# A change to a kernel

A Trainium2 kernel in raw Bass. Each change is traced through the code before it is run; then its result is given, and at the end why.

## The inputs

The reference program's inputs, by name, type and shape:

~~~text
x: float32 [3125, 128]
src: int32 [100000]
dst: int32 [100000]
edge_type_8: int32 [100000]
edge_weight1: float32 [100000, 1]
L0_gnn_W1l: float32 [128, 128]
L0_gnn_b1: float32 [128]
L0_gnn_W1r: float32 [128, 128]
L0_gnn_W2l: float32 [128, 128]
L0_gnn_b2: float32 [128]
L0_gnn_W2r: float32 [128, 128]
L1_gnn_q_w0: float32 [128, 128]
L1_gnn_q_b0: float32 [128]
L1_gnn_k_w0: float32 [128, 128]
L1_gnn_k_b0: float32 [128]
L1_gnn_v_w0: float32 [128, 128]
L1_gnn_v_b0: float32 [128]
L1_gnn_s_w0: float32 [128, 128]
L1_gnn_s_b0: float32 [128]
L1_gnn_q_w1: float32 [128, 128]
L1_gnn_q_b1: float32 [128]
L1_gnn_k_w1: float32 [128, 128]
L1_gnn_k_b1: float32 [128]
L1_gnn_v_w1: float32 [128, 128]
L1_gnn_v_b1: float32 [128]
L1_gnn_s_w1: float32 [128, 128]
L1_gnn_s_b1: float32 [128]
L2_gnn_Wq: float32 [128, 128]
L2_gnn_bq: float32 [128]
L2_gnn_Wk: float32 [128, 128]
L2_gnn_bk: float32 [128]
L2_gnn_Wv: float32 [128, 128]
L2_gnn_bv: float32 [128]
L2_gnn_Wo: float32 [128, 128]
L2_gnn_bo: float32 [128]
L2_gnn_edge_bias: float32 [8, 8]
L2_gnn_W1: float32 [128, 128]
L2_gnn_b1: float32 [128]
L2_gnn_W2: float32 [128, 128]
L2_gnn_b2: float32 [128]
L2_gnn_g1: float32 [128]
L2_gnn_be1: float32 [128]
L2_gnn_g2: float32 [128]
L2_gnn_be2: float32 [128]
L3_gnn_W1: float32 [128, 128]
L3_gnn_b1: float32 [128]
L3_gnn_W2: float32 [128, 128]
L3_gnn_b2: float32 [128]
~~~

## The kernel

This version passes the check below. Parts that the changes do not touch are left out, as marked.

~~~python
from contextlib import ExitStack
import concourse.bass as bass
from concourse import mybir
F32 = mybir.dt.float32
BF16 = mybir.dt.bfloat16
F8 = mybir.dt.float8e4
I32 = mybir.dt.int32
U8 = mybir.dt.uint8
ALU = mybir.AluOpType
ACT = mybir.ActivationFunctionType
AX = mybir.AxisListType
P = 128
N = 3125
E = 100000
D = 128
# ... lines 16 to 24 left out
GROUP = 14
GROUPS = 56
RING = 3
OUT = 2
# ... lines 29 to 91 left out
PASSES = len(KINDS)
# ... lines 93 to 104 left out
def in_stages(phase, after=0):
# ... lines 106 to 110 left out
def out_last(phase, after=0):
# ... lines 112 to 116 left out
def ordered(phase, order, after=0):
# ... lines 118 to 136 left out
def gnn_kernel(nc, A):
# ... lines 138 to 144 left out
    with ctx:
# ... lines 146 to 171 left out
        out_att = outs[:, :].rearrange("p (s j w) -> p s j w", s=OUT, j=GROUP)
        work = sb("work", [P, 8192])
# ... lines 174 to 213 left out
        before = sb("before", [P, 1], I32)
        small = sb("small", [P, 16])
        whole = sb("whole", [P, P])
        fenceT = sb("fenceT", [P, P])
        carT = sb("carT", [P, 3, P])
        carE = sb("carE", [P, 2, P])
        tails = sb("tails", [P, 3, D])
        contT = sb("contT", [P, P])
        contF = sb("contF", [P, P])
        head = sb("head", [P, AW])
        head_w = sb("head_w", [P, 3, HEADS])
        deg_sb = sb("deg_sb", [HI, LO])
        end_sb = sb("end_sb", [HI, LO])
        hist_tmp = sb("hist_tmp", [HI, LO])
        hist_pairs = sb("hist_pairs", [PAIR * HI, PAIR * LO])
        info = sb("info", [P, 5, NB])
        last_i = sb("last_i", [P, NB], I32)
        bn_st = sb("bn_st", [P, NB, 6])
        mean_var = sb("mean_var", [P, NB, 2])
        var = sb("var", [P, NB])
        root = sb("root", [P, NB])
        shift = var
        rinv = sb("rinv", [P, NB])
        rden = sb("rden", [P, NB, HEADS])
        UA = sb("UA", [P, 2, 2, HEADS, GROUP + 1])
        MLS = sb("MLS", [P, RING, 2, HEADS, GROUP + 1])
        MS, LS = MLS[:, :, 0, :, :], MLS[:, :, 1, :, :]
        fences = sb("fences", [P, 2, HEADS, GROUP + 1])
        DE = sb("DE", [P, 2, 2, HEADS, GROUP])
        LD = sb("LD", [P, 2, HEADS, GROUP + 1])
        last_rows = arena[0:NP, 0:NB * AW]
        kvq = arena[0:NP, NB * AW:NB * AW + QBUF * PER_BANK * 3 * D].rearrange(
            "p (s i f) -> p s i f", s=QBUF, f=3 * D)
        T1 = outs[:, 0:NB * D].rearrange("p (i f) -> p i f", f=D)
        aT = work[:, 0:NODES]
        T2 = work[:, NB * D:2 * NB * D].rearrange("p (i f) -> p i f", f=D)
        KN = KEEP[:, :].rearrange("p (i f) -> p i f", f=D)
        def node_rows(k):
            if KINDS[k] == SUM:
                return H
            w = AW if KINDS[k] == ATT else D
            return last_rows[:, 0:NB * w].rearrange("p (i f) -> p i f", f=w)
        dstf, bound, rank, column_no, later, equal = (work[:, i * STEPS:(i + 1) * STEPS] for i in range(6))
        rank_i = bound.bitcast(I32)
        column_no_i = later.bitcast(I32)
        part_less_i = rank[:, 0:P].bitcast(I32)
        below = arena[:, 0:SEVERAL * STEPS // 4].bitcast(U8).rearrange("p (a t) -> p a t", a=SEVERAL)
        other_i = arena[:, 7 * STEPS:8 * STEPS].bitcast(I32)
        other = arena[:, 8 * STEPS:9 * STEPS]
        edges_back = arena[:, 0:4 * STEPS].bitcast(I32).rearrange("p (t c) -> p t c", c=4)
        MORE_AT = NB * P + STEPS + GROUP * TYPES * (1 + HEADS)
        bias_flat = bias[:, :, :].rearrange("p t h -> p (t h)")
        brow = bias_flat[0:1, NB * P:NB * P + 17 * D].rearrange("p (i f) -> p i f", f=D)
        ROWS_AT = NB * P + 17 * D
        hot_hi = bias_flat[:, ROWS_AT:ROWS_AT + HEDGES * HI].bitcast(BF16).rearrange(
            "p (b j n e) -> p b j n e", b=2, j=HPAIRS, e=PAIR)
        LOW_AT = NB * P + STEPS
        brow_low = work[0:1, LOW_AT:LOW_AT + LINEAR * D].bitcast(BF16).rearrange("p (a i f) -> p a i f", a=2, f=D)
        brow_rest = work[0:1, LOW_AT + LINEAR * D:LOW_AT + 2 * LINEAR * D].rearrange("p (i f) -> p i f", f=D)
        GD, GS = GROUP * D, (GROUP + 1) * D
# ... lines 274 to 280 stand in the diff
        type_i = work[:, 6 * STEPS:7 * STEPS].bitcast(I32)
        hot_ty = work[:, NB * P + STEPS:NB * P + STEPS + GROUP * TYPES].rearrange("p (j k) -> p j k", k=TYPES)
        bias_k = work[:, NB * P + STEPS + GROUP * TYPES:MORE_AT].rearrange(
            "p (j h k) -> p j h k", k=TYPES, h=HEADS)
        REST_AT = 2 * NB * D + PER_BANK * D
        columns = work[:, LOW_AT + 17 * D + NB * P // 2:LOW_AT + 17 * D + NB * P // 2 + PICKED]
        columns_at = LOW_AT + 17 * D + NB * P // 2 + PICKED
        columns_turned = work[0:PICKED // 2, columns_at:columns_at + 2 * P].rearrange("p (a e) -> p a e", a=2)
        HOT = NB * P // 2
        hot_made = {(u, b): (bias_flat, work)[b][:, u * HOT:(u + 1) * HOT].bitcast(BF16).rearrange(
            "p (i e) -> p i e", e=P) for u in range(MAKE) for b in range(2)}
        hots_made = [flat[:, 0:MAKE * HOT].bitcast(BF16).rearrange("p (u i e) -> p u i e", u=MAKE, e=P)
                     for flat in (bias_flat, work)]
        source_rows = bias_flat[:, MAKE * HOT:MAKE * HOT + 2 * MAKE * P].rearrange("p (b u e) -> p b u e", b=2, u=MAKE)
        picked_rows = bias_flat[:, MAKE * HOT + 2 * MAKE * P:MAKE * HOT + 3 * MAKE * P].rearrange(
            "p (u e) -> p u e", u=MAKE)
        COUNT_AT = NB * SLOTS // 2
        count_sets = [arena[:, 0:COUNT_AT], arena[:, COUNT_AT:2 * COUNT_AT], outs[:, 0:COUNT_AT]]
        MASK_AT = FIRSTS * CELLS // 2
        masks = arena[0:FIRST_P, 0:MASK_AT].bitcast(BF16).rearrange("p (b c) -> p b c", b=FIRSTS)
        RAW_AT = MASK_AT + COPIES * SLICE
        raw = arena[:, MASK_AT:RAW_AT].bitcast(I32).rearrange("p (g e) -> p g e", e=SLICE)
        cell_no_i = arena[:, MASK_AT:MASK_AT + CELLS].bitcast(I32)
        lo_no_i = arena[:, RAW_AT:RAW_AT + P * RUN].bitcast(I32)
        crow = arena[:, RAW_AT:RAW_AT + 2 * 512].rearrange("p (b c) -> p b c", b=2)
        FLAT_AT = RAW_AT + 2 * 512
        flat_codes = arena[:, FLAT_AT:FLAT_AT + 2 * TURNED].bitcast(BF16).rearrange(
            "p (b a g e) -> p b a g e", b=2, a=2, e=SLICE)
        cell_no = outs[:, 0:CELLS]
        HOTS_AT = (P + KEYS) * BATCH // 2
        lo_hot = [outs[:, b * HOTS_AT:b * HOTS_AT + P * BATCH // 2].bitcast(BF16).rearrange(
            "p (h n c) -> p h n c", h=RUNS, c=RUN) for b in range(2)]
        key_hot = [outs[:, b * HOTS_AT + P * BATCH // 2:(b + 1) * HOTS_AT].bitcast(BF16).rearrange(
            "p (h n c) -> p h n c", h=RUNS, c=RUN) for b in range(2)]
        lo_no = outs[:, 2 * HOTS_AT:2 * HOTS_AT + P * RUN // 2].bitcast(BF16).rearrange("p (n c) -> p n c", c=RUN)
        TAB = COPIES * P // 2
        lo_tab = bias_flat[:, 0:TAB].bitcast(BF16)
        key_tab = bias_flat[:, TAB:2 * TAB].bitcast(BF16)
        key_no = bias_flat[:, 2 * TAB:2 * TAB + KEYS * RUN // 2].bitcast(BF16).rearrange("p (n c) -> p n c", c=RUN)
        SAME_AT = 7 * STEPS + 2 * BATCH
        code_i = work[:, SAME_AT:SAME_AT + STEPS].bitcast(I32)
        same = work[:, SAME_AT:SAME_AT + CELLS // 2].bitcast(BF16)
        REL_AT = SAME_AT + CELLS // 2 + 2 * BATCH
        key_no_i = work[:, REL_AT:REL_AT + KEYS * RUN].bitcast(I32)
        rel_i = work[:, REL_AT:REL_AT + TURNED].bitcast(I32).rearrange("p (g e) -> p g e", e=SLICE)
        lo_i = work[:, REL_AT + TURNED:REL_AT + 2 * TURNED].bitcast(I32).rearrange("p (g e) -> p g e", e=SLICE)
        running = [h_flat[:, b * SLOTS:(b + 1) * SLOTS].rearrange("p (r c) -> p r c", r=WIN) for b in range(2)]
        SROWS_AT = 2 * SLOTS
        slot_rows = [h_flat[0:CHALF, SROWS_AT + b * 2 * WIN * D:SROWS_AT + (b + 1) * 2 * WIN * D] for b in range(2)]
        HLO_AT = SROWS_AT + 4 * WIN * D
        hot_lo = h_flat[:, HLO_AT:HLO_AT + HEDGES * LO].bitcast(BF16).rearrange(
            "p (b j n e) -> p b j n e", b=2, j=HPAIRS, e=PAIR)
        ua_flat = UA[:, :, :, :, :].rearrange("p b a h t -> p (b a h t)")
        cell_slice = ua_flat[:, 0:COPIES].bitcast(I32)
        cell_window = ua_flat[:, 32:32 + COPIES]
        cell_after = ua_flat[:, 64:64 + COPIES]
        cell_after_i = ua_flat[:, 96:96 + COPIES].bitcast(I32)
        firsts_i = ua_flat[0:FIRST_P, 128:128 + FIRSTS].bitcast(I32)
# ... lines 339 to 351 left out
        def by_edge(a):
            return a.rearrange("p (f t) -> p t f", t=GROUP + 1)[:, 1:GROUP + 1, :]
        def column(a, t):
            return a.rearrange("p (f t) -> p f t", t=GROUP + 1)[:, :, t]
        banks_ps = ctx.enter_context(nc.psum_tensor("banks_ps", [P, 4 * 512], F32))
        bank = [banks_ps[:, b * 512:(b + 1) * 512] for b in range(4)]
# ... lines 358 to 362 left out
        msg = banks_ps[:, 0:GS]
        prod = pair_ps[:, 0:GD].rearrange("p (j f) -> p j f", j=GROUP)
        next_q = pair_ps[:, GD:GS]
# ... lines 366 to 371 left out
        LA = banks_ps[:, GS:GS + HEADS * (GROUP + 1)].rearrange("p (h t) -> p h t", h=HEADS)
# ... lines 373 to 404 left out
        s_on = sem("carried_on")
# ... lines 406 to 408 left out
        s_att = sem("att_steps")
        s_weigh = sem("weights_exped")
        s_rows = sem("att_rows_laid")
# ... lines 412 to 502 left out
        rows_base = {k: per_att(k, lambda j: 2) + scanned(k, -1) + k - 2 for k in range(PASSES)}
# ... lines 504 to 544 left out
        def slot_out(k, g):
            return out_att[:, g % OUT, :, :] if KINDS[k] == ATT else out_plain
        block = ctx.enter_context(nc.Block())
        @block.vector
        def _(v):
            done = [0]
            def step(ins, mark=None):
                done[0] += 1
                ins.then_inc(s_vec, 1)
                v.wait_ge(s_vec, done[0])
                if mark:
                    MARK[mark] = done[0]
# ... lines 557 to 583 left out
            def mapped(name, src, dst, b, row, more, mark=None):
                for i in range(*BLOCKS[b]):
                    ins = v.scalar_tensor_tensor(src[0:NP, i, :], src[0:NP, i, :], mean_var[0:NP, i, 0:1],
# ... lines 587 to 589 left out
                for i in range(*BLOCKS[b]):
                    ins = v.scalar_tensor_tensor(dst[0:NP, i, :], src[0:NP, i, :], rinv[0:NP, i:i + 1], more(i),
# ... lines 592 to 696 left out
            step(v.tensor_copy(tails[:, 1, :], small[:, 1:2].to_broadcast([P, P])))
            step(v.tensor_copy(tails[:, 0, :], small[:, 3:4].to_broadcast([P, P])), "whole")
# ... lines 699 to 717 left out
            ahead = work[:, 5 * STEPS:6 * STEPS].rearrange("p (g j) -> p g j", j=SPAN)
# ... lines 719 to 748 left out
            def cell_hots(n):
# ... lines 750 to 754 left out
                for hot, tab, no, width in ((lo_hot, lo_tab, lo_no, P), (key_hot, key_tab, key_no, KEYS)):
                    wide = [P, RUNS, width, RUN]
                    ins = v.tensor_tensor(hot[n % 2], tab[:, mine].rearrange("p (h c) -> p h c", c=RUN).unsqueeze(2)
# ... lines 758 to 822 left out
            def plain_group(k, g):
                v.wait_ge(s_spread, scanned(k, g))
                v.tensor_tensor_scan(sums_plain, decay_plain, msg, 0.0, ALU.add, ALU.max).then_inc(s_agg, 1)
# ... lines 826 to 832 left out
            def one_hots(k, g):
                v.wait_ge(s_tile, made_group(k, g) + 1)
                for u in made(k):
                    for piece in range(PIECES):
                        t0, t1 = piece * PIECE, (piece + 1) * PIECE
                        ins = v.tensor_tensor(hot_made[u, g % 2][:, t0:t1, :],
# ... lines 839 to 841 left out
            def take_block_apart(k, b):
# ... lines 843 to 850 left out
                rest = work[:, REST_AT:REST_AT + (b1 - b0) * D].rearrange("p (i f) -> p i f", f=D)
# ... lines 852 to 878 left out
                                    typef[:, first:first + GROUP].unsqueeze(2).to_broadcast([P, GROUP, TYPES]),
                                    iota_ps[:, 0:TYPES].unsqueeze(1).to_broadcast([P, GROUP, TYPES]),
                                    ALU.is_equal).then_inc(s_bias, 1)
                elif part == 1:
                    v.tensor_tensor(bias_k,
                                    hot_ty.unsqueeze(2).to_broadcast([P, GROUP, HEADS, TYPES]),
                                    ebias_ps.unsqueeze(1).to_broadcast([P, GROUP, HEADS, TYPES]),
                                    ALU.mult).then_inc(s_bias, 1)
                else:
                    v.tensor_reduce(bias[:, first:first + GROUP, :], bias_k, AX.X, ALU.add).then_inc(s_bias, 1)
            def part_a(k, g):
                s, b, first = g % RING, g % 2, g * GROUP
                n = 0
                def chain(ins):
                    nonlocal n
                    n += 1
                    ins.then_inc(s_att, 1)
                    v.wait_ge(s_att, after_a(k, g, n))
                wide = [P, GROUP, D]
                v.wait_ge(s_laid, g + (att_number(k) * GROUPS + 1))
                chain(v.copy_predicated(prod, late[:, first:first + GROUP].unsqueeze(2).to_broadcast(wide),
                                        next_q.unsqueeze(1).to_broadcast(wide)))
                if g + 1 < GROUPS:
                    move_on(k, g + 1)
                else:
                    part_b(k, g - 1)
                v.wait_ge(s_land[s], landed(k, g))
                chain(v.tensor_tensor(prod, prod, ring[:, s, :, 0:D], ALU.mult))
                scores = UA[:, b, 1, :, 1:GROUP + 1].rearrange("p h j -> p j h")
                chain(v.tensor_reduce(scores, prod.rearrange("p j (h c) -> p j h c", c=CH), AX.X, ALU.add))
                if k == 4:
                    chain(v.tensor_tensor(scores, scores, bias[:, first:first + GROUP, :], ALU.add))
                chain(v.tensor_tensor_scan(flat(MS[:, s, :, :]), flat(fences[:, b, :, :]), flat(UA[:, b, 1, :, :]), 0.0,
                                           ALU.add, ALU.max))
                chain(v.tensor_tensor(UA[:, b, 0, :, 1:GROUP + 1], MS[:, s, :, 0:GROUP],
                                      fences[:, b, :, 1:GROUP + 1], ALU.add))
                chain(v.tensor_tensor(DE[:, b, :, :, :], UA[:, b, :, :, 1:GROUP + 1],
                                      MS[:, s, :, 1:GROUP + 1].unsqueeze(1).to_broadcast([P, 2, HEADS, GROUP]),
                                      ALU.subtract))
                assert n == A_STEPS[k]
            def move_on(k, g):
                if g % SHARE == 0:
                    return
                rows3, left, n = window[:, g // SHARE % 2, :, :], QROWS - g % SHARE, window_moved(k, g)
                if n > 1:
                    v.wait_ge(s_moved, n - 1)
                v.copy_predicated(rows3[:, 0:left, :], next_on[:, g:g + 1].unsqueeze(2).to_broadcast([P, left, D]),
                                  rows3[:, 1:1 + left, :]).then_inc(s_moved, 1)
            def flat(a):
                return a.rearrange("p h t -> p (h t)")
            def part_b(k, g):
                s, b = g % RING, g % 2
                n = 0
                def chain(ins):
                    nonlocal n
                    n += 1
                    ins.then_inc(s_att, 1)
# ... lines 936 to 941 stand in the diff
                wts = LA[:, :, 1:GROUP + 1].rearrange("p h j -> p j h").unsqueeze(3).to_broadcast(
# ... lines 943 to 951 stand in the diff
                turned = cin_ps[:, 0:3 * P].rearrange("p (a q) -> p a q", a=3)
                if KINDS[k] == MAX:
                    step(v.tensor_tensor_scan(carT[:, 0, :], fenceT[:, :], turned[:, 0, :], NEG, ALU.add, ALU.max))
                else:
                    m = carT[:, 1, :]
                    step(v.tensor_tensor_scan(m, fenceT[:, :], turned[:, 1, :], 0.0, ALU.add, ALU.max))
                    step(v.tensor_copy(carE[:, 0, 0:1], fenceT[:, 0:1]))
                    step(v.tensor_tensor(carE[:, 0, 1:P], m[:, 0:P - 1], fenceT[:, 1:P], ALU.add))
                    step(v.tensor_tensor(carE[:, 0, :], carE[:, 0, :], m, ALU.subtract))
                    step(v.tensor_tensor(carE[:, 1, :], turned[:, 1, :], m, ALU.subtract), f"carry_in{k}")
                    v.wait_ge(s_cexp, att_number(k) + 1)
                    for i in (0, 2):
                        step(v.tensor_tensor(carT[:, i, :], turned[:, i, :], carE[:, 1, :], ALU.mult))
                        step(v.tensor_tensor_scan(carT[:, i, :], carE[:, 0, :], carT[:, i, :], 0.0,
                                                  ALU.mult, ALU.add))
                for i in (0, 1, 2) if KINDS[k] == ATT else (0,):
                    by_max = KINDS[k] == MAX or i == 1
                    step(v.memset(tails[:, i, 0:1], NEG if by_max else 0.0))
                    step(v.tensor_tensor(tails[:, i, 1:P], carT[:, i, 0:P - 1], (contF if by_max else contT)[:, 1:P],
                                         ALU.add if by_max else ALU.mult), f"carry{k}")
            def join_heads(k):
                v.wait_ge(s_cout, k - 1)
                if KINDS[k] != ATT:
                    v.wait_ge(s_head, 16 * (k - 1))
                    step(v.tensor_tensor(head[:, 0:D], head[:, 0:D], cout_ps[:, 0:D], ALU.max), f"head{k}")
                    return
                before_o, before_m, before_l = (cout_ps[:, i * P:(i + 1) * P].rearrange("p (h c) -> p h c", c=CH)
                                                for i in range(3))
                mx, dn = head[:, D:D + HEADS], head[:, D + HEADS:AW]
                wide = [P, HEADS, CH]
                step(v.tensor_copy(head_w[:, 2, :], before_m[:, :, 0]))
                v.wait_ge(s_head, 16 * (k - 1))
                step(v.tensor_tensor(head_w[:, 0, :], mx, head_w[:, 2, :], ALU.max))
                step(v.tensor_tensor(head_w[:, 1, :], mx, head_w[:, 0, :], ALU.subtract))
                step(v.tensor_tensor(head_w[:, 2, :], head_w[:, 2, :], head_w[:, 0, :], ALU.subtract), f"head_in{k}")
                v.wait_ge(s_hexp, att_number(k) + 1)
                old, new = head_w[:, 2, :], head_w[:, 1, :]
                vals = head[:, 0:D].rearrange("p (h c) -> p h c", c=CH)
                more = tails[:, 0, :].rearrange("p (h c) -> p h c", c=CH)
                step(v.tensor_tensor(vals, vals, new.unsqueeze(2).to_broadcast(wide), ALU.mult))
                step(v.tensor_tensor(more, before_o, old.unsqueeze(2).to_broadcast(wide), ALU.mult))
                step(v.tensor_tensor(vals, vals, more, ALU.add))
                step(v.tensor_tensor(dn, dn, new, ALU.mult))
                step(v.tensor_tensor(old, old, before_l[:, :, 0], ALU.mult))
                step(v.tensor_tensor(dn, dn, old, ALU.add))
                step(v.tensor_copy(mx, head_w[:, 0, :]), f"head{k}")
            def finish_setup():
                v.wait_ge(s_far, 1)
                step(v.tensor_scalar(slow_i[:, :], flag_ps[:, 300:301], 0.0, None, ALU.is_gt))
                step(v.tensor_scalar(small[:, 6:7], flag_ps[:, 300:301], 0.0, None, ALU.is_equal))
                step(v.tensor_scalar(late[:, :], work[:, 5 * STEPS:6 * STEPS], 0.0, small[:, 6:7], ALU.is_gt, ALU.mult),
                     "windows")
                step(v.tensor_copy(typef, type_i[:, :]))
                v.wait_ge(s_flagT, 1)
                step(v.tensor_copy(whole[:, :], flag_ps[:, 0:P]))
                step(v.tensor_copy(contT[:, :], flag_ps[:, P:2 * P]))
                step(v.tensor_scalar(contF[:, :], contT[:, :], -1.0, -NEG, ALU.add, ALU.mult))
                step(v.tensor_scalar(fenceT[:, :], whole[:, :], -1.0, -NEG, ALU.add, ALU.mult))
                step(v.memset(LD[:, :, :, :], 0.0))
                step(v.memset(ones_bf[:, :], 1.0))
            def prepare_weights():
                v.wait_ge(s_weights, 16 * N_WEIGHTS)
                step(v.tensor_copy(ebias_ps, ebias[:, :, :].rearrange("p k h -> p h k")))
                for name in ("L1_gnn_q_w0", "L1_gnn_q_w1", "L2_gnn_Wq"):
                    step(v.tensor_scalar(W[:, wi[name], :], W[:, wi[name], :], SCALE, None, ALU.mult))
                for name in ("L1_gnn_q_b0", "L1_gnn_q_b1", "L2_gnn_bq"):
                    step(v.tensor_scalar(brow[:, bi[name], :], brow[:, bi[name], :], SCALE, None, ALU.mult))
                parts = brow3[0:1, :, :], brow_low[:, 0, :, :], brow_low[:, 1, :, :]
                rest = brow[:, 0:LINEAR, :]
                for i, part in enumerate(parts):
                    step(v.tensor_copy(part, rest), "biases")
                    if i < 2:
                        step(v.tensor_tensor(brow_rest, rest, part, ALU.subtract))
                        rest = brow_rest
            def run_pass(k):
                if KINDS[k] != ATT:
                    begin_hots(k)
                    for g in range(GROUPS):
                        plain_group(k, g)
                    v.wait_ge(s_agg, scanned(k, GROUPS - 1))
                else:
                    part_a(k, 0)
                    for g in range(GROUPS):
                        if g + 1 < GROUPS:
# ... lines 1036 to 1043 stand in the diff
                             f"tails{k}")
            def fence_flags():
                step(v.tensor_scalar(flags[:, :, :], flags[:, :, :], -1.0, -NEG, ALU.add, ALU.mult), "fences")
            def degrees():
                v.wait_ge(s_hist, HGROUPS + 2)
                step(v.tensor_copy(hist_pairs[:, :], hist_ps[0:PAIR * HI, 0:PAIR * LO]), "pairs")
                step(v.memset(MLS[:, :, :, :, :], 0.0))
                v.wait_ge(s_hist, HGROUPS + 3)
                step(v.tensor_copy(deg_sb[:, :], hist_ps[0:HI, 256:256 + LO]))
                step(v.memset(hist_tmp[:, :], 1.0))
                step(v.tensor_tensor_scan(end_sb[:, :], hist_tmp[:, :], deg_sb[:, :], 0.0, ALU.mult, ALU.add),
                     "row_totals")
                v.wait_ge(s_off, 1)
                step(v.tensor_copy(small[0:HI, 4:5], flag_ps[0:HI, 256:257]))
                step(v.tensor_scalar(end_sb[:, :], end_sb[:, :], small[0:HI, 4:5], None, ALU.add), "info")
            deg, end, has, per_degree, tmp_n = (info[0:NP, i, :] for i in range(5))
            def node_tables():
                v.wait_ge(s_infold, 32)
                step(v.tensor_scalar(end, end, -1.0, 0.0, ALU.add, ALU.max))
                step(v.tensor_copy(last_i[0:NP, :], end))
                step(v.tensor_single_scalar(sum_i, last_i[:, :], SLICE.bit_length() - 1, ALU.arith_shift_right))
                step(v.tensor_copy(node_cell, sum_i))
                step(v.tensor_single_scalar(sum_i, node_no_i, WIN.bit_length() - 1, ALU.arith_shift_right))
                step(v.tensor_copy(node_part, sum_i))
                step(v.tensor_tensor(node_cell, node_cell, node_part, ALU.add))
                step(v.tensor_scalar(node_cell, node_cell, float(CELLS - 1), None, ALU.min))
                step(v.tensor_scalar(node_part, node_cell, 0.5 - CHALF / 2, 1.0 / CHALF, ALU.add, ALU.mult))
                step(v.tensor_scalar(node_part, node_part, ROUND, -ROUND, ALU.add, ALU.add))
                step(v.tensor_copy(node_part_i, node_part))
                step(v.tensor_single_scalar(node_part_i, node_part_i, 1, ALU.bitwise_and))
                step(v.tensor_copy(node_half, node_part_i))
                step(v.tensor_single_scalar(node_part_i, node_no_i, WIN - 1, ALU.bitwise_and))
                step(v.tensor_scalar(node_cell, node_cell, float(2 * WIN), None, ALU.mult))
                step(v.scalar_tensor_tensor(node_cell, node_part, -float(CBLOCK), node_cell, ALU.mult, ALU.add))
                step(v.scalar_tensor_tensor(node_cell, node_half, 1.0 - CBLOCK, node_cell, ALU.mult, ALU.add))
                step(v.tensor_copy(node_half, node_part_i))
                step(v.scalar_tensor_tensor(sum_i, node_half, 2.0, node_cell, ALU.mult, ALU.add), "last")
                step(v.tensor_scalar(has, deg, 1.0, None, ALU.min))
                step(v.tensor_scalar(tmp_n, deg, 1.0, None, ALU.max))
                step(v.reciprocal(tmp_n, tmp_n))
                step(v.tensor_tensor(per_degree, tmp_n, has, ALU.mult))
            def joined(k, b, name):
                v.wait_ge(s_node[b], node_count(k, b))
                rows3 = tiles(node_rows(k), b)
                if KINDS[k] == SUM:
                    step(v.tensor_tensor(rows3, rows3, spread(per_degree, b), ALU.mult))
                    v.wait_ge(s_act, job_end(f"xw{k}", b))
                    step(v.tensor_tensor(rows3, rows3, tiles(KN, b), ALU.add), f"{name}_{b}")
                else:
                    step(v.tensor_tensor(rows3, rows3, spread(has, b), ALU.mult))
                    step(v.tensor_tensor(rows3, rows3, tiles(H, b), ALU.add), f"{name}_{b}")
            def attended(k, b, mark=None):
                b0, b1 = BLOCKS[b]
                v.wait_ge(s_node[b], node_count(k, b))
                rows3 = tiles(node_rows(k), b)
                r3 = rden[0:NP, b0:b1, :]
                dens = rows3[:, :, D + HEADS:AW]
                if k == 4:
                    step(v.tensor_scalar(dens, dens, 1e-16, None, ALU.add))
                step(v.reciprocal(r3, dens))
                step(v.tensor_tensor(r3, r3, spread(has, b, HEADS), ALU.mult))
                vals = rows3[:, :, 0:D].rearrange("p i (h c) -> p i h c", c=CH)
                step(v.tensor_tensor(vals, vals, r3.unsqueeze(3).to_broadcast([NP, b1 - b0, HEADS, CH]), ALU.mult),
                     mark)
            def projected(k, name, b, n_w):
                b0, b1 = BLOCKS[b]
                used = kvq_count(k, b) - 16 * kvq_stores(b)
                if b == 0:
                    v.wait_ge(s_brow, 16 * (att_number(k) + 1))
                if used:
                    v.wait_ge(s_kvq[b % QBUF], used)
                for i in range(b0, b1):
                    j = JOB[name, b][0] + i - b0
                    ps = bank[j % 4][0:NP, :]
                    v.wait_ge(s_pe, j + 1)
                    if n_w == 4:
                        v.tensor_tensor(KN[0:NP, i, :], ps[:, 3 * D:4 * D], bias_row[0:NP, 3 * D:4 * D], ALU.add)
                    v.tensor_tensor(kvq[:, b % QBUF, i - b0, :], ps[:, 0:3 * D], bias_row[0:NP, 0:3 * D],
                                    ALU.add).then_inc(s_evict, 1)
                v.wait_ge(s_evict, job_end(name, b))
# ... lines 1124 to 1130 stand in the diff
                v.wait_ge(s_pe, j + 1)
                ps = bank[j % 4][0:NP, 0:(b1 - b0) * D].rearrange("p (i f) -> p i f", f=D)
                v.tensor_tensor(tiles(dst, b), ps, tiles(residual, b), ALU.add).then_inc(s_evict, 1)
                v.wait_ge(s_evict, TAKEN[j])
            def plus(dst, a, b, mark=None):
                step(v.tensor_tensor(dst, dst, a, ALU.add), mark)
            v.wait_ge(s_cells, 1)
            cells_pass()
            for stage, b in ordered("sage1", (0, 1)):
                if stage == 0:
                    joined(0, b, "lin0")
                else:
                    take_block_apart(1, b)
            v.wait_ge(s_brows, 16)
            counts_pass()
            fence_flags()
            for stage, b in ordered("sage2", (3, 2, 1, 0, 4)):
                if stage == 0:
                    joined(1, b, "lin1")
                elif stage == 1:
                    v.wait_ge(s_relu, NBLK + b + 1)
                    plus(tiles(XR, b), tiles(H, b), b)
                    moments("in2", XR, b)
                elif stage == 2:
                    inverse_root("in2", b, True)
                elif stage == 4:
                    projected(2, "qkvs2", b, 4)
                    if b == NBLK - 1:
                        clear_carries(2, "qkvs2")
            run_pass(2)
            carry_scan(2)
            join_heads(2)
            for stage, b in out_last("conv1"):
                if stage == 0:
                    attended(2, b)
                    plus(tiles(node_rows(2), b)[:, :, 0:D], tiles(KN, b), b, f"in3_{b}")
                elif stage == 1:
                    projected(3, "qkvs3", b, 4)
                    if b == NBLK - 1:
                        clear_carries(3, "qkvs3")
            run_pass(3)
            carry_scan(3)
            join_heads(3)
            for stage, b in out_last("conv2"):
                if stage == 3:
                    projected(4, "qkv4", b, 3)
                    if b == NBLK - 1:
                        clear_carries(4, "qkv4")
                elif stage == 0:
                    attended(3, b)
                    plus(tiles(XR, b), tiles(KN, b), b)
                    plus(tiles(XR, b), tiles(node_rows(3), b)[:, :, 0:D], b)
                    moments("in4", XR, b)
                elif stage == 1:
                    inverse_root("in4", b, True)
            v.wait_ge(s_norm, 3 * NBLK)
            xr3 = XR[0:NP, :, :]
# ... lines 1188 to 1225 left out
        def _(act):
# ... lines 1227 to 1244 left out
            def lay_counts(n):
# ... lines 1246 to 1251 left out
                for i in range(2):
                    first = WIN * (n % PER_CBLOCK * BATCH + i * each)
                    ins = act.copy(count_set(0, b)[:, :, first:first + WIN * each].rearrange(
                                       "p t (c r) -> p c t r", r=WIN),
                                   bank[n % 2 * 2 + i][:, 0:each * KEYS].rearrange("p (c t r) -> p c t r", c=each, r=WIN))
                ins.then_inc(s_counts, 1)
            def lay_tables(j):
                g0, g1 = j * TURN, min((j + 1) * TURN, COPIES)
                act.wait_ge(s_turn, j + 1)
                act.copy(lo_tab[:, g0 * P:g1 * P], cin_ps[:, 0:(g1 - g0) * P])
                act.copy(key_tab[:, g0 * P:g1 * P], cout_ps[:, 0:(g1 - g0) * P]).then_inc(s_tabs, 1)
            def lay_slots(k, b):
                act.wait_ge(s_lin, at(k, b) + 1)
                if at(k, b) >= 2:
                    act.wait_ge(s_slots[b % 2], slots_stored(k, b) - 16)
                act.copy(slot_rows[b % 2], cout_ps[0:CHALF, 0:2 * WIN * D]).then_inc(s_slot, 1)
            def cells_pass():
                act.wait_ge(s_turned, 1)
                act.copy(columns_turned, cin_ps[0:PICKED // 2, 0:2 * P].rearrange("p (a e) -> p a e", a=2))\
                    .then_inc(s_turned_sb, 1)
                for j in range(CROW_PIECES):
                    n = min(PIECE_CELLS + 1, CELLS - j * PIECE_CELLS)
                    act.wait_ge(s_crow, j + 1)
                    if j >= 2:
                        act.wait_ge(s_vec, MARK[f"same{j - 2}"])
                    act.copy(crow[:, j % 2, 0:n], crow_ps[j][:, 0:n]).then_inc(s_crow_sb, 1)
                for b in range(2):
                    lay_tables(b)
                    for n in batches(b):
                        lay_counts(n)
                for j in range(2, TURNS):
                    lay_tables(j)
                for b in range(2, NCB):
                    for n in batches(b):
                        lay_counts(n)
                    lay_slots(0, b - 2)
                lay_slots(0, NCB - 2)
                lay_slots(0, NCB - 1)
            def take_root(name, b):
                b0, b1 = BLOCKS[b]
                act.wait_ge(s_vec, MARK[f"var_{name}_{b}"])
                act.activation(root[0:NP, b0:b1], var[0:NP, b0:b1], ACT.Sqrt).then_inc(s_root, 1)
            def scale_rows(name, b):
                act.wait_ge(s_vec, MARK[f"rinv_{name}_{b}"])
                for i in range(*BLOCKS[b]):
                    ins = act.activation(H[0:NP, i, :], XR[0:NP, i, :], ACT.Relu, bias=shift[0:NP, i:i + 1],
                                         scale=rinv[0:NP, i:i + 1])
                ins.then_inc(s_norm, 1)
                scaled[0] += 1
                NORM[name, b] = scaled[0]
            def stage_far(k, s, first):
                act.copy(near_idx[:, s, 0, :], src_i[:, bass.ds(first, GROUP)]).then_inc(s_idx, 1)
                act.activation(near_idx[:, s, 1, :], dst_i[:, bass.ds(first, GROUP)], ACT.Copy)\
                    .then_inc(s_idx, 1)
            def weigh(k, b, g):
                act.wait_ge(s_att, after_a(k, g, A_STEPS[k]))
                act.activation(LD[:, b, :, 1:GROUP + 1], DE[:, b, 0, :, :], ACT.Exp).then_inc(s_weigh, 1)
                act.activation(dB[b].rearrange("p (h c t) -> p h c t", h=HEADS, c=CH)[:, :, :, 1:GROUP + 1],
                               DE[:, b, 0, :, :].unsqueeze(2).to_broadcast([P, HEADS, CH, GROUP]), ACT.Exp)\
                    .then_inc(s_weigh, 1)
# ... lines 1312 to 1318 stand in the diff
                    carry_on(s, 1 - b)
                act.wait_ge(s_store[b], store_done)
# ... lines 1321 to 1327 stand in the diff
            def last_max(s, b):
                act.copy(UA[:, b, 1, :, 0], MS[:, (s - 1) % RING, :, GROUP])
            def lay_queries(k, s, b, g):
                first_of = g // SHARE + 1 if g else 0
                if g == 0 or g % SHARE == SHARE - 1 and g + 1 < GROUPS:
                    act.wait_ge(s_window[first_of % 2], window_landed(k, first_of))
                last_max(s, b)
                lay_fences(b, g)
                rows3 = window[:, g // SHARE % 2, :, :]
                if g % SHARE:
                    act.wait_ge(s_moved, window_moved(k, g))
                act.copy(next_q, rows3[:, 1, :])
                act.copy(prod, rows3[:, 0, :].unsqueeze(1).to_broadcast([P, GROUP, D])).then_inc(s_laid, 1)
            def lay_far(k, s, b, g):
                last_max(s, b)
                lay_fences(b, g)
                act.wait_ge(s_query, (g + (att_number(k) * GROUPS + 1)) * (16 * GROUP))
                act.copy(prod, far_q[k]).then_inc(s_laid, 1)
            def begin_carry(k):
                weigh(k, 0, 0)
                act.wait_ge(s_vec, MARK[f"cleared{k}"])
                carry_on(RING - 1, 0)
            def weigh_last(k):
                weigh(k, (GROUPS - 1) % 2, GROUPS - 1)
                carry_on((GROUPS - 2) % RING, (GROUPS - 1) % 2)
            def near_pass(k):
                lay_queries(k, 0, 0, 0)
                begin_carry(k)
                lay_queries(k, 1, 1, 1)
                for g in range(GROUPS):
                    if g + 2 < GROUPS:
                        weigh(k, (g + 1) % 2, g + 1)
                        lay_queries(k, (g + 2) % RING, g % 2, g + 2)
                    if g + 1 == GROUPS:
                        weigh_last(k)
                    lay_rows(k, g % RING, g % 2, g, stored(k, g))
            def far_pass(k):
                for s in range(RING):
                    stage_far(k, s, s * GROUP)
                lay_far(k, 0, 0, 0)
                begin_carry(k)
                lay_far(k, 1, 1, 1)
                def far_group(s, b, g, store_done):
                    weigh(k, 1 - b, g + 1)
                    lay_far(k, (s + 2) % RING, b, g + 2)
                    lay_rows(k, s, b, g, store_done)
                    stage_far(k, s, (g + RING) * GROUP)
                SIX = RING * OUT
                whole_sixes = (GROUPS - RING) // SIX
                with act.Fori(0, whole_sixes) as it:
                    for i in range(SIX):
                        far_group(i % RING, i % OUT, it * SIX + i, it * (16 * SIX // OUT) + stored(k, i))
                for g in range(whole_sixes * SIX, GROUPS):
                    if g + 1 == GROUPS:
                        weigh_last(k)
                    if g + 2 < GROUPS:
                        weigh(k, (g + 1) % 2, g + 1)
# ... lines 1385 to 1388 left out
            def run_pass(k):
# ... lines 1390 to 1400 left out
                for g in range(GROUPS + 1):
                    if g:
                        lay_sums(k, g - 1)
                    if g < GROUPS:
                        act.copy(decay_plain.rearrange("p (f t) -> p f t", t=GROUP + 1),
# ... lines 1406 to 1408 left out
                        act.copy(by_edge(msg)[:, 0:landed_to, :], ring_plain[:, g % RING, 0:landed_to, :])
                        if picks(k, g):
                            act.wait_ge(s_upright, made_group(k, g) + 1)
                            act.copy(by_edge(msg)[:, landed_to:GROUP, :], upright_ps[g % 2])
                        act.copy(column(msg, 0), column(sums_plain, GROUP) if g else zero_bf[:, 0:D])\
# ... lines 1414 to 1416 left out
            def lay_sums(k, g):
# ... lines 1418 to 1423 left out
                for j0, j1 in HALVES if g == GROUPS - 1 else [(0, GROUP)]:
                    act.copy(out_plain[:, j0:j1, :], by_edge(sums_plain)[:, j0:j1, :]).then_inc(s_rows, 1)
# ... lines 1426 to 1511 left out
        def _(pe):
# ... lines 1513 to 1540 left out
            def carry_turns(k):
                n = 3 if KINDS[k] == ATT else 1
                if KINDS[k] == ATT:
                    pe.wait_ge(s_vec, MARK[f"tails{k}"])
                else:
                    pe.wait_ge(s_rows, rows_base[k] + GROUPS + 1)
                for i in range(n):
                    src = tails[:, i, :] if KINDS[k] == ATT else out_plain[:, GROUP - 1, :]
# ... lines 1549 to 1551 left out
                for i in range(n):
                    ins = pe.transpose(cout_ps[:, i * P:(i + 1) * P], tails[:, i, :], ident[:, :])
# ... lines 1554 to 1658 left out
            def slot_linear(k, b):
# ... lines 1660 to 1664 left out
                for r in range(WIN):
                    for h in range(2):
                        c0, c1 = h * CHALF, min((h + 1) * CHALF, n)
                        column = (2 * r + h) * D
                        ins = pe.matmul(cout_ps[0:c1 - c0, column:column + D], running[b % 2][:, r, c0:c1],
# ... lines 1670 to 1723 left out
            pe.matmul(flag_ps[:, P:2 * P], tails[:, 1, :], ident[:, :], start=True, stop=True)
            pe.matmul(flag_ps[:, 0:P], tails[:, 0, :], ident[:, :], start=True, stop=True).then_inc(s_flagT, 1)
# ... lines 1726 to 1801 left out
        def _(sp):
# ... lines 1803 to 1838 left out
            def store_rows(k):
# ... lines 1840 to 1845 left out
                for g in range(GROUPS):
                    for half, (j0, j1) in enumerate(HALVES if g == GROUPS - 1 else [(0, GROUP)]):
                        if KINDS[k] == ATT:
                            sp.wait_ge(s_rows, rows_base[k] + 2 * (g + 1) + half)
                        else:
                            sp.wait_ge(s_rows, rows_base[k] + g + 1 + half)
                        sp.dma_start(dst[:, (g * GROUP + j0) * w:(g * GROUP + j1) * w],
                                     slot_out(k, g)[:, j0:j1, :].rearrange("p j f -> p (j f)"))\
# ... lines 1854 to 1946 left out
        def _(pool):
# ... lines 1948 to 2013 left out
            def take_block_apart(b):
# ... lines 2015 to 2017 left out
                rest = work[:, REST_AT:REST_AT + (b1 - b0) * D].rearrange("p (i f) -> p i f", f=D)
# ... lines 2019 to 2109 left out
~~~

## The check

Each version is built for the chip and then run in the instruction-level simulator with its race detector on. The run must end, and the outputs must be finite and agree with the reference within bounds. A version can fail by a data race, a semaphore race, a deadlock, NaN or inf, wrong values, a read of memory that it has not written, or a refusal by the build. The simulator fills memory that was never written with NaN and refuses most reads of bytes that still belong to an earlier tile. The race detector takes semaphore waits and drains, with what follows from them, as order. Queue order serves between TensorE's matmuls and transposes, except in the row-tile case below; on another engine it does not order a compute instruction's write after an earlier compute instruction's read, whatever the distance. It also counts as data races, when nothing orders them, two engines on one PSUM bank and 32-partition quadrant, reads included; two matmuls from different row tiles of one tiling mode into one bank and quadrant; and two Pool instructions in which different Q7 cores both read or both write the same 16 partitions, the cores being counted from each operand's start partition. A wait on an engine's compute instruction covers its earlier compute instructions. Most reads of SBUF or PSUM bytes last written under another tensor's name are refused, padding included.

## Change 1, to the kernel above

~~~diff
--- before.py
+++ after.py
@@ -274,7 +274,6 @@
         far_q = {k: (KEEP[:, 0:GD] if k == 4 else H[:, 0:GROUP, :].rearrange("p j f -> p (j f)"))
                  .rearrange("p (j f) -> p j f", j=GROUP) for k in range(PASSES) if KINDS[k] == ATT}
         dB = [work[:, b * GS:(b + 1) * GS] for b in range(2)]
-        OS = [work[:, (2 + b) * GS:(3 + b) * GS] for b in range(2)]
         lohi = work[:, 0:STEPS].bitcast(BF16).rearrange("p (a t) -> p a t", a=2)
         lohi_i = work[:, 2 * STEPS:4 * STEPS].bitcast(I32).rearrange("p (a t) -> p a t", a=2)
         typef = work[:, NB * P:NB * P + STEPS]
@@ -936,6 +935,8 @@
                     v.wait_ge(s_att, after_b(k, g, n))
                 v.wait_ge(s_weigh, g * 3 + (weigh_base[k] + 3))
                 v.wait_ge(s_on, g + (att_number(k) * GROUPS + 1))
+                if g:
+                    v.wait_ge(s_rows, rows_base[k] + 2 * g)
                 chain(v.tensor_tensor_scan(flat(LS[:, s, :, :]), flat(LD[:, b, :, :]), flat(LA), 0.0,
                                            ALU.mult, ALU.add))
                 vals = ring[:, s, :, D:2 * D].rearrange("p j (h c) -> p j h c", c=CH)
@@ -943,9 +944,7 @@
                     [P, GROUP, HEADS, CH])
                 chain(v.tensor_tensor(by_edge(msg).rearrange("p j (h c) -> p j h c", c=CH), vals, wts,
                                       ALU.mult))
-                if g >= 2:
-                    v.wait_ge(s_rows, rows_base[k] + 2 * (g - 1))
-                chain(v.tensor_tensor_scan(OS[b], dB[b], msg, 0.0, ALU.mult, ALU.add))
+                chain(v.tensor_tensor_scan(msg, dB[b], msg, 0.0, ALU.mult, ALU.add))
                 assert n == B_STEPS
             def carry_scan(k):
                 v.wait_ge(s_cin, cin_count(k))
@@ -1036,8 +1035,8 @@
                             part_a(k, g + 1)
                         if g + 2 != GROUPS:
                             part_b(k, g)
-                    b = (GROUPS - 1) % 2
-                    step(v.tensor_copy(tails[:, 0, :], column(OS[b], GROUP)))
+                    v.wait_ge(s_rows, rows_base[k] + 2 * GROUPS + 1)
+                    step(v.tensor_copy(tails[:, 0, :], column(msg, GROUP)))
                     for i, a in ((1, MS), (2, LS)):
                         step(v.tensor_copy(tails[:, i, :].rearrange("p (h c) -> p h c", c=CH),
                                            a[:, (GROUPS - 1) % RING, :, GROUP].unsqueeze(2).to_broadcast([P, HEADS, CH])),
@@ -1124,7 +1123,7 @@
             def clear_carries(k, name):
                 v.wait_ge(s_evict, job_end(name, NBLK - 1))
                 step(v.memset(banks_ps[:, :], 0.0))
-                step(v.memset(work[:, 0:4 * GS], 0.0), f"cleared{k}")
+                step(v.memset(work[:, 0:2 * GS], 0.0), f"cleared{k}")
             def with_residual(name, dst, residual, b):
                 b0, b1 = BLOCKS[b]
                 j = JOB[name, b][0]
@@ -1312,7 +1311,7 @@
             def carry_on(s, to):
                 act.activation(LA[:, :, 1:GROUP + 1], DE[:, to, 1, :, :], ACT.Exp).then_inc(s_weigh, 1)
                 act.copy(LA[:, :, 0], LS[:, s, :, GROUP])
-                act.copy(column(msg, 0), column(OS[1 - to], GROUP)).then_inc(s_on, 1)
+                act.copy(column(msg, 0), column(msg, GROUP)).then_inc(s_on, 1)
             def lay_rows(k, s, b, g, store_done):
                 act.wait_ge(s_att, after_b(k, g, B_STEPS))
                 if not (isinstance(g, int) and g >= GROUPS - 2):
@@ -1321,7 +1320,7 @@
                 act.copy(out_att[:, b, :, D:AW].rearrange("p j (a h) -> p j a h", a=2),
                          MLS[:, s, :, :, 1:GROUP + 1].rearrange("p a h j -> p j a h")).then_inc(s_rows, 1)
                 for j0, j1 in HALVES if isinstance(g, int) and g == GROUPS - 1 else [(0, GROUP)]:
-                    act.copy(out_att[:, b, j0:j1, 0:D], by_edge(OS[b])[:, j0:j1, :]).then_inc(s_rows, 1)
+                    act.copy(out_att[:, b, j0:j1, 0:D], by_edge(msg)[:, j0:j1, :]).then_inc(s_rows, 1)
             def lay_fences(b, g):
                 act.copy(fences[:, b, :, :],
                          flags[:, bass.ds(g, 1), :].to_broadcast([P, HEADS, GROUP + 1]))
~~~

### Trace

1. Hunks in order.
 - (a) Drops the name `OS`, `work` columns 2·GS to 4·GS.
 - (b) `part_b` gains `v.wait_ge(s_rows, rows_base[k] + 2 * g)` for g ≥ 1, ahead of the `LS` scan.
 - (c) The last scan goes from `OS[b]` to `msg`, in place in PSUM; the wait for 2(g−1) goes.
 - (d) `run_pass` on Vector waits `s_rows` for 2·GROUPS+1 and copies `tails[:, 0, :]` from `column(msg, GROUP)`.
 - (e) The `work` memset shrinks to 2·GS columns.
 - (f) `carry_on` copies `column(msg, GROUP)` to `column(msg, 0)`.
 - (g) `lay_rows` copies from `by_edge(msg)`.

2. Shapes. GS = 15·128 = 1920 fp32 columns, so `msg` covers banks 0, 1, 2 and most of bank 3 of `banks_ps`. `LA` starts at column 1920, also in bank 3. `prod` and `next_q` are in `pair_ps`, a separate tensor; its declaration is left out. Feature f's step t is at 15f+t: `column(msg, 0)` is t=0, `by_edge` is t=1..14.

3. Is the in-place scan legal and right? `tensor_tensor_scan(msg, dB[b], msg, 0.0, ALU.mult, ALU.add)` has `dB` in SBUF and one PSUM tensor input. The Trainium skill allows Vector only one PSUM tensor input, and a 4-byte write to PSUM is allowed; both hold. Input and output are the same pattern element for element, so no write runs ahead onto an unread element. The 2-port hazard of overlapping operands needs SBUF operands and a single source, neither of which is the case. At t=0 `dB` is 0, so the state restarts at `msg` column 0 and column 0 is rewritten with its own value. Values equal those that `OS` held.

4. Who sets the zeros of `dB` column 0? The memset of `work[:, 0:2 * GS]` covers both `dB` buffers exactly, and the Exp writes only `[:, :, :, 1:GROUP + 1]`. They stay zero.

5. First carry. `begin_carry` does `weigh(k, 0, 0)`, waits `MARK[f"cleared{k}"]`, then `carry_on`. It now reads `column(msg, GROUP)`, not `OS[1]`. `step(v.memset(banks_ps[:, :], 0.0))` precedes the marked memset, so the column is zero and that write is ordered before the read.

6. Vector by hand. The order is part_a(0), part_a(1), part_b(0), part_a(2), part_b(1), and so on. Scalar: lay 0, `begin_carry`, lay 1, weigh 1, lay 2, lay_rows(0), weigh 2, lay 3, lay_rows(1). part_b(0) needs `s_weigh` base+3 and `s_on` first count: `begin_carry` gives both. lay_rows(0) waits `after_b(k, 0, B_STEPS)`, runs `carry_on(0, 1)`, waits the store, then raises `s_rows` by 1 and by 1. part_b(1) waits base+2: exactly lay_rows(0) complete.

7. Does `carry_on` ahead of the row copies spoil the rows? It writes t=0 of `msg` and `LA`; the row copy reads t=1..14. Disjoint bytes, same engine. Its own source is t=14 and its target t=0, so the instruction does not overlap itself either.

8. Can Vector touch banks 0 to 3 while Scalar copies rows? This is the sharpest question, since a collision goes by bank and quadrant. After part_b(g), Vector runs part_a(g+2), whose operands are `prod`, `next_q`, `ring`, `UA`, `MS`, `fences`, `DE`, `late`, `bias` and, through `move_on`, `window` and `next_on`; none is in `banks_ps`. The next access is the `LS` scan of part_b(g+1), reading `flat(LA)` in bank 3. The new wait for 2(g+1) stands before that scan, not merely before the product, so Scalar's last read in lay_rows(g) has completed. A wait placed at the product would have left the `LA` read open; this one does not.

9. Middle trip, g=30. part_b(30) waits base+60, which is groups 0 to 29 at two increments each. The removed wait for 58 protected `OS` two groups back and is implied by 60. `s_weigh` base+93 and `s_on` come from carry_on inside lay_rows(29), earlier on Scalar than its row copies. No wait is lost.

10. Does the tighter wait close a cycle? lay_rows(g) needs b(g), a(g+1) through `weigh`, lay g+2, and the store of g−2. Lay g+2 needs a(g+1) and, in the far pass, queries staged by `stage_far` after lay_rows(g−1). The tail (step 11) apart, Vector issues part_a(g+2) before part_b(g+1), and of other engines' work part_a(g+2) waits only for lay g+2 and landings. Every edge points to earlier work; the left-out gather code must wait for part_b of groups already issued to reuse `ring`, which the passing order also demands.

11. Tail. part_b(54) runs inside part_a(55) and waits base+108, that is lay_rows(53), which runs at Scalar's g=53 after weigh(54) and lay 55; neither needs part_b(54). lay_rows(54) follows b(54), without `carry_on`. Then `weigh_last` waits a(55), reachable since part_b(54) is done, and `carry_on` copies t=14 of group 54 into t=0. part_b(55) waits `s_on` and base+110, lay_rows(54). t=14 is not overwritten before that carry, as the product of group 55 is behind `s_on`.

12. The count 2·GROUPS+1 = 113. Groups 0 to 54 give 110; group 55 gives one for the `MLS` copy and one for each of the two `HALVES` (the store loop waits with `half` 0 and 1). 113 is reached exactly, and lay_rows(55) needs nothing of Vector after b(55).

13. Next use of the banks. Scalar's last `msg` reads precede the `s_rows` wait, hence `tails{k}`; `carry_turns` on TensorE waits `MARK[f"tails{k}"]`. TensorE work behind that wait follows those reads, and the `tails` copy itself is a step before the mark.

14. Far pass. In the `Fori` g is not an int, so `carry_on` always runs; groups 48 to 55 are python ints and behave as above. Lines 1385 to 1388 are left out, but the remaining calls match `near_pass`.

15. The bytes of `work` from 3840 to 7680 are no longer zeroed in the passes. `T2` and `REST_AT` views there are scratch in the printed definitions; their writers are left out. No printed reader takes the memset's zeros other than through `OS`.

16. Semaphores. Printed increments of `s_rows` are all on Scalar, in queue order, and the new waits are thresholds on that one stream, so no other increment can meet them.

17. Forecast: the change should pass. The riskiest new access is Scalar's row copy out of `msg` against the next group's Vector accesses in banks 0 to 3; `v.wait_ge(s_rows, rows_base[k] + 2 * g)` before the `LS` scan closes it, and the 2·GROUPS+1 wait closes the tail. What remains is the unseen code around `work` and `pair_ps`.

Verdict before the run: it passes the check (chance of passing: 86 in 100).

### Result

The version passed the check. It also gave the right result on a Trainium2 chip.

## Why change 1 passed

A near version failed with a data race:

~~~text
PsumBankConflict: PSUM bank conflict (core 0): DVE READ(banks_ps) and the earlier Activation READ(banks_ps) both use PSUM bank 3, partitions 0-31, and nothing orders them: the earlier instruction is Activation instruction #477 and engine DVE is only synchronized with Activation instructions through #475.
Prior Instruction I-11393 : ACT TensorCopy out=[dt.float32@outs_set:[[4032, 128], [144, 14], [1, 128]]] in=[dt.float32@banks_ps_set+1:[[2048, 128], [1, 14], [15, 128]]]  update:S[att_rows_laid]++1
[cut]
~~~

From that version to this one:

~~~diff
--- before.py
+++ after.py
@@ -936,4 +936,6 @@
                 v.wait_ge(s_weigh, g * 3 + (weigh_base[k] + 3))
                 v.wait_ge(s_on, g + (att_number(k) * GROUPS + 1))
+                if g:
+                    v.wait_ge(s_rows, rows_base[k] + 2 * g)
                 chain(v.tensor_tensor_scan(flat(LS[:, s, :, :]), flat(LD[:, b, :, :]), flat(LA), 0.0,
                                            ALU.mult, ALU.add))
@@ -941,6 +943,4 @@
                 wts = LA[:, :, 1:GROUP + 1].rearrange("p h j -> p j h").unsqueeze(3).to_broadcast(
                     [P, GROUP, HEADS, CH])
-                if g:
-                    v.wait_ge(s_rows, rows_base[k] + 2 * g)
                 chain(v.tensor_tensor(by_edge(msg).rearrange("p j (h c) -> p j h c", c=CH), vals, wts,
                                       ALU.mult))
@@ -1036,4 +1036,5 @@
                         if g + 2 != GROUPS:
                             part_b(k, g)
+                    v.wait_ge(s_rows, rows_base[k] + 2 * GROUPS + 1)
                     step(v.tensor_copy(tails[:, 0, :], column(msg, GROUP)))
                     for i, a in ((1, MS), (2, LS)):
~~~

The easiest place to break is PSUM bank 3. `msg` fills columns 0 to 1919 of `banks_ps`, and `LA` starts at 1920, so both use bank 3 (columns 1536 to 2047). Once rows are copied straight from `msg`, Scalar's `by_edge(msg)` copy in `lay_rows` meets Vector's `LS` scan of `flat(LA)`. Without the new wait that scan needs only `s_weigh` and `s_on`, and `carry_on` raises both before the row copies.

The near version waited on `s_rows` only ahead of the product, after that scan. Its message shows DVE reading bank 3 with nothing ordering it after Activation #477 (I-11393), a 14 by 128 copy stepping 15 through `banks_ps`: the row copy. The DVE side is not named; likely it is the `LA` scan. DVE was synchronized only through #475, likely the `carry_on` copy.

Here `v.wait_ge(s_rows, rows_base[k] + 2 * g)` stands before the scan. The last group copies in two halves, so the tail needs `2 * GROUPS + 1`, 110 + 3 = 113, before `column(msg, GROUP)` is read. The near version lacked that too; that tail pair alone was not run.

The deciding rule, two engines on one bank and quadrant with reads included, is in the message and in the Trainium skill's PSUM page.

The trace in hindsight. The forecast was right. Step 8 decided it: it set Scalar's row copy against the `LA` read in bank 3, and noted that a wait at the product would have left that read open, which is the near version's fault. Step 12's 113 closes the tail. Step 15 misnames a unit, since 3840 to 7680 are fp32 columns of `work`, not bytes. Step 2 left the `pair_ps` declaration unseen, step 10 relied on left-out gather code, step 14 on left-out lines of the far pass, and step 15 on unseen writers of `work`. The pass settles these for the runs made: no bank conflict, hang or wrong value arose from them. The chip result was also right.

To carry over. When a result moves in place into PSUM, find the other engine's first access to any column of those banks, neighbours such as `LA` and plain reads included, and check that the wait for the old readers stands before it, at the tail as well.
